# A change to a kernel

A Trainium2 kernel in Tile for eight cores. Each change is traced through the code before it is run; then its result is given, and at the end why.

## The inputs

From the reference program:

~~~python
kernel_name = 'mk_seq_postln_d1_jaxref_r8_4fed11'
~~~

The reference program's inputs, by name, type and shape, before any split over the cores:

~~~text
L0_attn_x: bfloat16 [4, 512, 256]
L0_attn_W_in: bfloat16 [256, 512]
L0_attn_conv_w: bfloat16 [256, 256, 4]
L0_attn_conv_b: bfloat16 [256]
L0_attn_W_x: bfloat16 [256, 160]
L0_attn_W_dt: bfloat16 [128, 256]
L0_attn_b_dt: bfloat16 [256]
L0_attn_A_log: bfloat16 [256, 16]
L0_attn_D: bfloat16 [256]
L0_attn_W_out: bfloat16 [256, 256]
L0_ffn_w_router: bfloat16 [256]
L0_ffn_wq: bfloat16 [256, 2048]
L0_ffn_bq: bfloat16 [2048]
L0_ffn_wk: bfloat16 [256, 1024]
L0_ffn_bk: bfloat16 [1024]
L0_ffn_wv: bfloat16 [256, 1024]
L0_ffn_bv: bfloat16 [1024]
L0_ffn_wo: bfloat16 [2048, 256]
L0_ffn_w_gate: bfloat16 [256, 1024]
L0_ffn_w_up: bfloat16 [256, 1024]
L0_ffn_w_down: bfloat16 [1024, 256]
L0_ffn_ln1_w: bfloat16 [256]
L0_ffn_ln2_w: bfloat16 [256]
~~~

## The kernel

This version passes the check below.

~~~python
import math
import numpy as np
import concourse.bass as bass
from concourse import mybir
from concourse.libnrt import PhysicalAddress, get_dma_mask_from_physical, logical_to_physical_core_id
F32, F16, BF, U32 = mybir.dt.float32, mybir.dt.float16, mybir.dt.bfloat16, mybir.dt.uint32
A = mybir.AluOpType
AF = mybir.ActivationFunctionType
X = mybir.AxisListType.X
EIGHT = ("core_a", "core_b", "hbm")
def input_shard_spec():
    return {
        "L0_attn_x": (("core_a", "core_b"), None, None),
        "L0_attn_W_dt": (None, "hbm"),
        "L0_attn_b_dt": ("hbm",),
        "L0_attn_A_log": ("hbm", None),
        "L0_attn_D": ("hbm",),
        "L0_ffn_wq": (None, EIGHT),
        "L0_ffn_bq": (EIGHT,),
        "L0_ffn_wk": (None, EIGHT),
        "L0_ffn_bk": (EIGHT,),
        "L0_ffn_wv": (None, EIGHT),
        "L0_ffn_bv": (EIGHT,),
    }
C_I, C_Z, C_IOTA, C_IOTB, C_TCOL, C_BAT, C_I2 = 0, 128, 376, 440, 504, 508, 516
C_END = 580
CH = [(0, 128), (128, 256), (384, 128)]
def _const16():
    p = np.arange(128)
    c = np.zeros((128, C_END), np.float32)
    c[:, C_I:C_I + 128] = np.eye(128)
    c[p, C_Z + 120 + p // 16] = 1.0
    c[:, C_IOTA:C_IOTA + 64] = np.arange(64)[None, :]
    c[:, C_IOTB:C_IOTB + 64] = 511 - 2 * np.arange(64)[None, :]
    c[:, C_TCOL:C_TCOL + 4] = p[:, None] + 128 * np.arange(4)[None, :]
    c[:, C_I2:C_I2 + 64] = (p[:, None] % 64 == np.arange(64)[None, :])
    c[:, C_BAT:C_BAT + 8] = 512 * (np.arange(8) // 2)[None, :]
    return c.astype(np.float16)
def _trig():
    inv = 1.0 / 10000.0 ** (np.arange(0, 128, 2, dtype=np.float32) / np.float32(128))
    ang = np.arange(512, dtype=np.float32)[:, None] * inv.astype(np.float32)
    return np.concatenate([np.cos(ang), np.cos(ang), np.sin(ang), np.sin(ang)], -1).astype(np.float16)
def kernel(tc, ins, outs):
    nc = tc.nc
    ve, sc, pe, gp, sp = nc.vector, nc.scalar, nc.tensor, nc.gpsimd, nc.sync
    out = outs[0][:, :, :].flatten_outer_dims()
    W = {k: ins[k][tuple(slice(None) for _ in ins[k].shape)] for k in ins}
    cst_d = nc.inline_tensor(_const16(), name="cst16")
    eye_d = nc.inline_tensor(np.eye(128, dtype=np.float32), name="eye32")
    trig_d = nc.inline_tensor(_trig(), name="trig16")
    ENG = mybir.EngineType
    with (
        tc.sbuf_pool(name="w", bufs=1) as wp,
        tc.sbuf_pool(name="t", bufs=2) as tp,
        tc.psum_pool(name="ps", bufs=1) as pp,
    ):
        def psum(tag, bufs):
            return pp.tile([128, 512], F32, tag=tag, bufs=bufs, name=f"ps_{tag}")
        def psA():
            return psum("A", 2)
        def psB():
            return psum("B", 4)
        def psO():
            return psum("O", 1)
        def T(shape, dt, name):
            return wp.tile(list(shape), dt, name=name)
        yall0 = T([128, 8, CH[0][1]], F16, "yall0")
        yp = {c: T([128, CH[c][1]], F16, f"yp{c}") for c in (1, 2)}
        ball = [T([128, 8, 128 if n_ == 128 else 256], BF, f"ball{c}") for c, (_, n_) in enumerate(CH)]
        xg = T([128, 8, 130], F16, "xg")
        aall = T([128, 8, 64], BF, "aall")
        fall = T([128, 2, 256], BF, "fall")
        xn = T([128, 4, 256], BF, "xn")
        cw = T([128, 2, 1024], BF, "cw")
        cst = T([128, C_END], F16, "cst")
        win = T([128, 2, 512], BF, "win")
        wx = T([128, 2, 160], BF, "wx")
        wdt = T([128, 128], BF, "wdt")
        wout = T([128, 2, 256], BF, "wout")
        rowsL = T([32, 128], BF, "rowsL")
        alog = T([128, 2, 16], BF, "alog")
        cbr = T([128, 256], BF, "cbr")
        bvr = T([128, 128], BF, "bvr")
        dbc = T([128, 128], BF, "dbc")
        I32 = T([128, 128], F32, "I32")
        wrb = T([128, 256], BF, "wrb")
        zz = T([128, 256], F16, "zz")
        ve.memset(zz[:], 0.0)
        bdr2 = T([128, 2, 2, 64], BF, "bdr2")
        ve.memset(cbr[:], 0.0)
        ve.memset(bdr2[:], 0.0)
        ve.memset(bvr[:], 0.0)
        onesr = T([128, 256], F16, "onesr")
        ve.memset(onesr[:], 1.0)
        ve.memset(rowsL[:], 0.0)
        cwv = W["L0_attn_conv_w"].rearrange("(h o) i k -> h o (i k)", h=2)
        xv = W["L0_attn_x"][0].rearrange("(i p) c -> p i c", p=128)
        winv = W["L0_attn_W_in"].rearrange("(h p) c -> p h c", p=128)
        sp.dma_start(out=cst[:, 0:C_I + 128], in_=cst_d[:, 0:C_I + 128])
        sc.dma_start(out=xn[:, 0, :], in_=xv[:, 0, :])
        sc.dma_start(out=cw[:, 0, :], in_=cwv[0])
        sp.dma_start(out=win[:, :, 0:256], in_=winv[:, :, 0:256])
        sp.dma_start(out=cw[:, 1, :], in_=cwv[1])
        sc.preload_act_table_set("natural_log_exp_and_others")
        for j in range(2):
            gp.dma_start(out=alog[64 * j:64 * j + 64], in_=W["L0_attn_A_log"].rearrange("(s p) n -> p s n", p=64))
        gp.dma_start(out=cbr[0:1, :], in_=W["L0_attn_conv_b"][None, :])
        gp.dma_start(out=bdr2[0:1], in_=W["L0_attn_b_dt"].rearrange("(z c) -> z c", z=2)[None, :, None, :].to_broadcast([1, 2, 2, 64]))
        sp.dma_start(out=xn[:, 1:3, :], in_=xv[:, 1:3, :])
        sp.dma_start(out=cst[:, C_I + 128:], in_=cst_d[:, C_I + 128:])
        sp.dma_start(out=wx[:], in_=W["L0_attn_W_x"].rearrange("(h p) c -> p h c", p=128))
        sp.dma_start(out=wdt[:], in_=W["L0_attn_W_dt"][:, :])
        sp.dma_start(out=dbc[:], in_=W["L0_attn_D"][None, :].to_broadcast([128, 128]))
        sp.dma_start(out=xn[:, 3, :], in_=xv[:, 3, :])
        sp.dma_start(out=win[:, :, 256:512], in_=winv[:, :, 256:512])
        sp.dma_start(out=wout[:], in_=W["L0_attn_W_out"].rearrange("(h p) c -> p h c", p=128))
        sp.dma_start(out=I32[:], in_=eye_d[:])
        sp.dma_start(out=wrb[:], in_=W["L0_ffn_w_router"][None, :].to_broadcast([128, 256]))
        row_src = [("L0_ffn_bq", 2), ("L0_ffn_bk", 1), ("L0_ffn_ln1_w", 2), ("L0_ffn_ln2_w", 2), ("L0_ffn_w_router", 2)]
        r0 = {}
        n = 0
        for name, k in row_src:
            r0[name] = n
            sp.dma_start(out=rowsL[n:n + k, :], in_=W[name].rearrange("(k c) -> k c", c=128))
            n += k
        sp.dma_start(out=bvr[0:1, :], in_=W["L0_ffn_bv"][None, :])
        G = T([128, 4, 512], F16, "G")
        sp.dma_start(out=G[:, :, 256:512], in_=trig_d.rearrange("(i p) c -> p i c", p=128))
        wqk = T([128, 2, 3, 128], BF, "wqk")
        wv_ = T([128, 2, 128], BF, "wv_")
        wo = T([128, 16, 256], BF, "wo")
        wg = T([128, 2, 1024], BF, "wg")
        wu = T([128, 2, 1024], BF, "wu")
        wd = T([128, 8, 256], BF, "wd")
        sp.dma_start(out=wqk[:, :, 0:2, :], in_=W["L0_ffn_wq"].rearrange("(h p) (a c) -> p h a c", p=128, a=2))
        sp.dma_start(out=wqk[:, :, 2, :], in_=W["L0_ffn_wk"].rearrange("(h p) c -> p h c", p=128))
        sp.dma_start(out=wv_[:], in_=W["L0_ffn_wv"].rearrange("(h p) c -> p h c", p=128))
        sp.dma_start(out=wo[:], in_=W["L0_ffn_wo"].rearrange("(j p) c -> p j c", p=128))
        sp.dma_start(out=wg[:], in_=W["L0_ffn_w_gate"].rearrange("(h p) c -> p h c", p=128))
        sp.dma_start(out=wu[:], in_=W["L0_ffn_w_up"].rearrange("(h p) c -> p h c", p=128))
        sp.dma_start(out=wd[:], in_=W["L0_ffn_w_down"].rearrange("(j p) c -> p j c", p=128))
        I16 = cst[:, C_I:C_I + 128]
        pid_v = ve.partition_id()
        half_v = ve.snap(pid_v % 2)
        pid_p = pe.partition_id()
        half_p = pe.snap(pid_p % 2)
        oth_p = pe.snap(1 - pid_p % 2)
        bat_p = pe.snap((pid_p // 2) * 2)
        pid_g = gp.partition_id()
        half_g = gp.snap(pid_g % 2)
        def const(v, name):
            t = T([128, 1], F32, name)
            gp.memset(t[:], v)
            return t
        eps5 = const(1e-5, "eps5")
        eps6 = const(1e-6, "eps6")
        epsr = const(1e-11, "epsr")
        epsb = const(2.5e-11, "epsb")
        ones16 = T([128, 128], F16, "ones16")
        gp.memset(ones16[:], 1.0)
        for c in (1, 2):
            gp.memset(yp[c][:], 0.0)
        gp.memset(fall[:], 0.0)
        cT = T([128, 2, 4, 256], F16, "cT")
        cwr = cw[:].rearrange("p h (i k) -> p h i k", k=4)
        E16 = T([128, 2048], F16, "E16")
        EA = T([128, 2048], BF, "EA")
        a32 = T([128, 2, 16], F32, "a32")
        ah = T([128, 2, 16], BF, "ah")
        D2 = T([128, 2, 512], F16, "D2")
        wdt2 = T([128, 2, 2, 64], BF, "wdt2")
        xs = T([128, 2, 512], F16, "xs")
        wxB = T([128, 2, 2, 128], F16, "wxB")
        diagD = T([128, 128], F16, "diagD")
        xT = T([128, 2, 512], BF, "xT")
        xcp = T([128, 2, 516], F16, "xcp")
        gp.memset(xcp[:, :, 0:3], 0.0)
        u = T([128, 2, 512], F16, "u")
        BC = T([128, 2, 512], F16, "BC")
        du = T([128, 512], F16, "du")
        sr = T([128, 512], F16, "sr")
        dAr = {k: [T([128, k, 512 // k + 2], F32, f"dA{k}_{j}") for j in range(4)] for k in (2, 4)}
        bur = {k: [T([128, k, 512 // k + 2], F16, f"bu{k}_{j}") for j in range(4)] for k in (2, 4)}
        HH = [T([128, 16, n_ + 2], F16, f"HH{c}") for c, (_, n_) in enumerate(CH)]
        st = T([128, 4, 6], F32, "st")
        mv = T([128, 4, 2], F32, "mv")
        ow = T([128, 4], F32, "ow")
        lv = T([128, 3, 4], F32, "lv")
        dl = T([128, 2, 4], F32, "dl")
        sg = T([128, 4], F32, "sg")
        nbg = T([128, 4], F32, "nbg")
        rstd = T([128, 4], F32, "rstd")
        rc = T([128, 2, 4], F32, "rc")
        junk = T([128, 4, 256], F32, "junk")
        score = T([128, 4], F32, "score")
        wrf = T([128, 256], F32, "wrf")
        sw = T([128, 1], F32, "sw")
        PX = T([128, 4, 32], F16, "PX")
        vecs = T([128, 32], F32, "vecs")
        vrot = T([128, 32], F32, "vrot")
        wrot = T([128, 2, 3, 128], BF, "wrot")
        rrot = T([32, 128], BF, "rrot")
        wrc = T([128, 2], F16, "wrc")
        iot = T([128, 2, 32], F16, "iot")
        iot4 = T([128, 4, 32], F16, "iot4")
        cnt = T([128, 4, 2], F32, "cnt")
        scale = 1.0 / math.sqrt(128.0)
        scr = T([128, 4], F16, "scr")
        tcol = T([128, 4], F16, "tcol")
        def vec(name, k=0):
            j = r0[name] + k
            return vecs[:, j:j + 1]
        def v2(ap, n):
            return ap[:, 0:2 * n].rearrange("p (h t) -> p h t", h=2)
        def evict(eng, dst, src):
            if eng is sc:
                sc.activation(dst, src, AF.Copy)
            else:
                ve.tensor_copy(dst, src)
        def warm(k, n):
            ps = psB()
            for _ in range(k):
                pe.matmul(ps[:, 0:n], zz[:, 0:128], zz[:, 0:n], start=True, stop=True)
        def conv_weights(oh):
            for ih in range(2):
                ps = psB()
                for k in range(4):
                    pe.matmul(ps[:, k * 128:(k + 1) * 128], cwr[:, oh, ih * 128:(ih + 1) * 128, k], I16, start=True, stop=True)
                evict(sc if ih == 0 else ve, cT[:, ih, :, oh * 128:(oh + 1) * 128], ps[:].rearrange("p (k o) -> p k o", k=4))
        def f1(c, eng, bank=psA):
            t0, n = CH[c]
            ps = bank()
            for h in range(2):
                for i in range(n // 128):
                    pe.matmul(ps[:, h * n + i * 128:h * n + (i + 1) * 128], xn[:, t0 // 128 + i, h * 128:(h + 1) * 128], I16, start=True, stop=True)
            evict(eng, xT[:, :, t0:t0 + n], v2(ps, n))
        def f2(c, bank=psA):
            t0, n = CH[c]
            ps = bank()
            for o in range(2):
                for h in range(2):
                    pe.matmul(ps[:, o * n:(o + 1) * n], win[:, h, o * 128:(o + 1) * 128], xT[:, h, t0:t0 + n], start=(h == 0), stop=(h == 1))
            return lambda eng: evict(eng, xcp[:, :, 3 + t0:3 + t0 + n], v2(ps, n))
        def conv_mms(c, ps):
            t0, n = CH[c]
            for o in range(2):
                first = True
                for h in range(2):
                    for k in range(4):
                        pe.matmul(ps[:, o * n:(o + 1) * n], cT[:, h, k, o * 128:(o + 1) * 128], xcp[:, h, t0 + k:t0 + k + n], start=first, stop=False)
                        first = False
                        yield
                pe.matmul(ps[:, o * n:(o + 1) * n], cbr[:, o * 128:(o + 1) * 128], onesr[:, 0:n], start=False, stop=True)
                yield
        def run(gen, k=99):
            for _ in range(k):
                if next(gen, 1):
                    return
        def silu_a(ps, w, tag):
            e = tp.tile([128, w], F32, tag=tag, name=tag)
            sc.activation(e[:], ps[:, 0:w], AF.Exp, scale=-1.0)
            sc.activation(e[:], e[:], AF.Ln, bias=1.0)
            sc.activation(e[:], e[:], AF.Exp, scale=-1.0)
            return e
        def f3u(c, ps, e):
            t0, n = CH[c]
            ve.tensor_tensor(u[:, :, t0:t0 + n], v2(ps, n), v2(e, n), A.mult)
            return lambda: sc.activation(xs[:, :, t0:t0 + n], v2(ps, n), AF.Copy)
        def f4(c, eng):
            t0, n = CH[c]
            sl = slice(t0, t0 + n)
            ps = psA()
            pb = (psB if c == 0 else psA)()[:, 0:2 * n]
            for h in range(2):
                pe.matmul(ps[:, 0:n], wx[:, h, 0:128], u[:, h, sl], start=(h == 0), stop=(h == 1))
            dt = tp.tile([128, 256], F16, tag="dt", name="dt")
            evict(eng, dt[:, 0:n], ps[:, 0:n])
            def bc_mm():
                for z in range(2):
                    for h in range(2):
                        pe.matmul(pb[:, z * n:(z + 1) * n], wxB[:, h, z, :], u[:, h, sl], start=(h == 0), stop=(h == 1))
            def wdt_mm():
                for z in range(2):
                    o = ps[:, z * n:(z + 1) * n]
                    pe.matmul(o, wdt2[:, z].rearrange("p j c -> p (j c)"), dt[:, 0:n], start=True, stop=False)
                    pe.matmul(o, bdr2[:, z].rearrange("p j c -> p (j c)"), onesr[:, 0:n], start=False, stop=True)
            p = tp.tile([128, 512], F32, tag="p", name="p")
            def softplus():
                sp_exp()
                sp_ln()
            def sp_exp():
                sc.activation(p[:, 0:2 * n], ps[:, 0:2 * n], AF.Exp)
            def sp_ln():
                sc.activation(p[:, 0:2 * n], p[:, 0:2 * n], AF.Ln, bias=1.0)
            def bc():
                sc.activation(BC[:, :, sl], pb.rearrange("p (h t) -> p h t", h=2), AF.Copy)
            def fin():
                ve.scalar_tensor_tensor(D2[:, :, sl], v2(p, n), 20.0, v2(ps, n), A.min, A.max)
                for z in range(2):
                    q = slice(64 * z, 64 * z + 64)
                    ve.tensor_tensor(du[q, sl], D2[q, z, sl], u[q, bass.ds(half_v, 1), sl].rearrange("p a t -> p (a t)"), A.mult)
            return bc_mm, wdt_mm, (sp_exp, sp_ln) if c == 1 else softplus, bc, fin
        def gate(t0, n):
            sl = slice(t0, t0 + n)
            ps = psA()
            for h in range(2):
                pe.matmul(ps[:, 0:n], win[:, h, bass.ds(half_p * 128 + 256, 128)], xT[:, h, sl], start=(h == 0), stop=(h == 1))
            e = silu_a(ps, n, f"eg{n}")
            return lambda: ve.tensor_tensor(sr[:, sl], ps[:, 0:n], e[:], A.mult)
        ybank = psum("Y", 1)
        units = []
        for c, (_, n_) in enumerate(CH):
            units += [(c, g, 512 // n_) for g in range(0, 16, 512 // n_)]
        first = {c: min(i for i, w in enumerate(units) if w[0] == c) for c in range(3)}
        pdu = {}
        dub_ = {}
        hcs = {}
        def ring(i):
            c, g0, k = units[i]
            return dAr[k][i % 4], bur[k][i % 4]
        def bcast(i):
            c, g0, k = units[i]
            t0, n = CH[c]
            sl = slice(t0, t0 + n)
            pd, pu = psB(), psB()
            pdu[i] = (pd, pu)
            for j in range(k):
                g = g0 + j
                pe.matmul(pd[:, j * n:(j + 1) * n], EA[:, g * 128:(g + 1) * 128], D2[:, g // 8, sl], start=True, stop=True)
            for j in range(k):
                g = g0 + j
                pe.matmul(pu[:, j * n:(j + 1) * n], E16[:, g * 128:(g + 1) * 128], du[:, sl], start=True, stop=True)
        on_pool = (3, 11)
        direct = (0, 1)
        def dub_act(i):
            pd, pu = pdu[i]
            if i in direct:
                dub_[i] = pu
            else:
                dub = tp.tile([128, 512], F16, tag="dub", bufs=4, name="dub")
                dub_[i] = dub
                sc.activation(dub[:], pu[:], AF.Copy)
        def da_act(i):
            c, g0, k = units[i]
            sc.activation(ring(i)[0][:, :, 2:], pdu[i][0][:].rearrange("p (j t) -> p j t", j=k), AF.Exp)
        def act(i):
            dub_act(i)
            da_act(i)
        def bu(i):
            c, g0, k = units[i]
            t0, n = CH[c]
            (gp if i in on_pool else ve).tensor_tensor(ring(i)[1][:, :, 2:], dub_[i][:].rearrange("p (j t) -> p j t", j=k),
                             BC[:, 0:1, t0:t0 + n].to_broadcast([128, k, n]), A.mult)
        def carry(i):
            c, g0, k = units[i]
            if c:
                gp.tensor_copy(ring(i)[1][:, :, 1], HH[c - 1][:, g0:g0 + k, CH[c - 1][1] + 1])
        def scan(i):
            c, g0, k = units[i]
            f = lambda ap: ap.rearrange("p j t -> p (j t)")
            dA, bu_ = ring(i)
            ve.tensor_tensor_scan(f(HH[c][:, g0:g0 + k, :]), f(dA[:]), f(bu_[:]), 0.0, A.mult, A.add)
        def hc(i, eng=None):
            c, g0, k = units[i]
            t0, n = CH[c]
            h = tp.tile([128, 512], F16, tag="hc", bufs=6, name="hc")
            hcs[i] = h
            (eng or gp).tensor_tensor(h[:].rearrange("p (j t) -> p j t", j=k), HH[c][:, g0:g0 + k, 2:],
                                      BC[:, 1:2, t0:t0 + n].to_broadcast([128, k, n]), A.mult)
        def nsum(i):
            c, g0, k = units[i]
            t0, n = CH[c]
            y = ybank[:, t0:t0 + n]
            if g0 == 0:
                pe.matmul(y, diagD[:], u[:, bass.ds(half_p, 1), t0:t0 + n].rearrange("p a t -> p (a t)"), start=True, stop=False)
            for j in range(k):
                g = g0 + j
                pe.matmul(y, cst[:, C_Z + 120 - 8 * g:C_Z + 248 - 8 * g], hcs[i][:, j * n:(j + 1) * n], start=False, stop=(g == 15))
        def fetch(i):
            bcast(i)
            act(i)
        def prep(i):
            bu(i)
            carry(i)
        def step(i, hc_eng=None, lag=4, ahead=2):
            if ahead and i + ahead < len(units):
                fetch(i + ahead)
                if i + ahead in on_pool:
                    prep(i + ahead)
            if i + 1 < len(units) and i + 1 not in on_pool:
                prep(i + 1)
            if i - lag >= 0:
                nsum(i - lag)
            scan(i)
            hc(i, hc_eng)
        def late_prep():
            ve.reduce_sum(sw[:], wrb[:], axis=X)
            gp.tensor_scalar(sw[:], sw[:], -1.0 / 256, None, A.mult)
            sc.activation(wrf[:], wrb[:], AF.Identity, bias=sw[:])
            gp.tensor_scalar(rrot[:, 0:64], rowsL[:, 64:128], -1.0, 1.0, A.mult, A.mult)
            gp.tensor_copy(rrot[:, 64:128], rowsL[:, 0:64])
            ps = psA()
            pe.matmul(ps[:, 0:32], rowsL[:], I16[0:32, 0:32], start=True, stop=True)
            pe.matmul(ps[:, 32:64], rrot[:], I16[0:32, 0:32], start=True, stop=True)
            sc.activation(vecs[:], ps[:, 0:32], AF.Copy)
            sc.activation(vrot[:], ps[:, 32:64], AF.Copy)
            j = r0["L0_ffn_bq"]
            gp.tensor_scalar(vecs[:, j:j + 2], vecs[:, j:j + 2], scale, None, A.mult)
            gp.tensor_scalar(vrot[:, j:j + 2], vrot[:, j:j + 2], scale, None, A.mult)
            gp.tensor_copy(wrc[:], vecs[:, r0["L0_ffn_w_router"]:r0["L0_ffn_w_router"] + 2])
            for z in range(2):
                gp.tensor_copy(iot[:, z, :], cst[:, bass.ds(half_g * 32 + (C_IOTB if z else C_IOTA), 32)])
            gp.tensor_tensor(tcol[:], cst[:, C_TCOL:C_TCOL + 4], cst[:, bass.ds(C_BAT + pid_g, 1)].to_broadcast([128, 4]), A.add)
            for t in range(4):
                gp.tensor_copy(iot4[:, t, :], iot[:, 0 if t in (0, 3) else 1, :])
        def late_prep2():
            sc.activation(wrot[:, :, :, 0:64], wqk[:, :, :, 64:128], AF.Copy, scale=-1.0)
            sc.activation(wrot[:, :, :, 64:128], wqk[:, :, :, 0:64], AF.Copy)
        shared = [yall0[:], yp[1][:], yp[2][:], ball[0][:], ball[1][:], ball[2][:], xg[:], aall[:], fall[:]]
        with tc.collective(replica_groups=[list(range(8))], sems=9, shared_outs=shared) as cc:
            S = cc.sems
            def p2p(body):
                for arm in tc.SwitchCoreId([ENG.Pool], n=256):
                    r = arm.logical % 8
                    par = arm.node_id_4 & 1
                    def send(dst, src, to, sem):
                        pd = logical_to_physical_core_id(arm.logical - r + to, par, trn_type="TRN2")
                        pa = PhysicalAddress.from_phys(pd)
                        cc.remote_dma(dst, src, remote_sem=sem, pid=pa.pnc, routing_id=pa.rid,
                                      dma_engine_mask=get_dma_mask_from_physical(arm.pa.phys, pd))
                    def inc(frm):
                        ps_ = logical_to_physical_core_id(arm.logical - r + frm, par, trn_type="TRN2")
                        return bin(get_dma_mask_from_physical(ps_, arm.pa.phys)).count("1")
                    body(r, send, inc)
            def make_yg(c):
                t0, n = CH[c]
                yg = T([128, n], F16, f"yg{c}")
                ve.tensor_tensor(yg[:], ybank[:, t0:t0 + n], sr[:, t0:t0 + n], A.mult)
                return yg
            def send_y0():
                yg = make_yg(0)
                i = cc.remote_dma_broadcast_einops(yall0[:], yg[:], remote_sem=S[0], repeat="R p f -> S p R f")
                cc.wait_inc(S[0], i, acquire=[yall0[:]])
            def swap_y(c):
                yg = make_yg(c)
                sem = {1: S[1], 2: S[5]}[c]
                def swap(r, send, inc):
                    send(yp[c][:], yg[:], r ^ 1, sem)
                    cc.wait_inc(sem, inc(r ^ 1), acquire=[yp[c][:]])
                p2p(swap)
                return yg
            pso = {}
            def post_pre(c):
                t0, n = CH[c]
                nt = n // 128
                tt = t0 // 128
                ps = psO() if c == 1 else psA()
                pso[c] = ps
                pe.matmul(ps[:, 0:nt * 256], I16, xn[:, tt:tt + nt, :].rearrange("p i f -> p (i f)"), start=True, stop=False)
                for i in range(nt):
                    o = ps[:, i * 256:(i + 1) * 256]
                    for h in range(2):
                        pe.matmul(o[:, h * 128:(h + 1) * 128], xs[:, h, t0 + i * 128:t0 + (i + 1) * 128], I16, start=False, stop=False)
            def post_y0():
                o = pso[0][:, 0:256]
                for h in range(2):
                    pe.matmul(o, yall0[:, bass.ds(bat_p + h, 1), :].rearrange("p a t -> p (a t)"), wout[:, h, :], start=False, stop=(h == 1))
            def post_y(c, y, which, last):
                nt = CH[c][1] // 128
                for i in range(nt):
                    pe.matmul(pso[c][:, i * 256:(i + 1) * 256], y[:, i * 128:(i + 1) * 128],
                              wout[:, bass.ds(which, 1), :].rearrange("p a f -> p (a f)"), start=False, stop=(last and i == nt - 1))
            def tiles(c):
                t0, n = CH[c]
                return [(t0 // 128 + i, pso[c][:, i * 256:(i + 1) * 256]) for i in range(n // 128)]
            def cols(c):
                t0, n = CH[c]
                return slice(t0 // 128, (t0 + n) // 128)
            def moments(c):
                for t, o in tiles(c):
                    ve.bn_stats(st[:, t, :], o)
                for t, o in tiles(c):
                    ve.bn_aggr(mv[:, t, :], st[:, t, :])
            def stats(cs_):
                cs = slice(cols(cs_[0]).start, cols(cs_[-1]).stop)
                sc.activation(lv[:, 0, cs], mv[:, cs, 1], AF.Ln, bias=eps5[:])
                sc.activation(rstd[:, cs], lv[:, 0, cs], AF.Exp, scale=-0.5)
                for c in cs_:
                    for t, o in tiles(c):
                        ve.tensor_tensor_reduce(out=junk[:, t], in0=o, in1=wrf[:], op0=A.mult, op1=A.add,
                                                accum_out=ow[:, t:t + 1], scale=1.0, scalar=0.0)
                ve.tensor_tensor(score[:, cs], ow[:, cs], rstd[:, cs], A.mult)
                sc.activation(lv[:, 1, cs], mv[:, cs, 1], AF.Ln, scale=1.0 + 1e-6, bias=epsr[:])
                sc.activation(sg[:, cs], lv[:, 1, cs], AF.Exp, scale=-0.5)
                ve.scalar_tensor_tensor(nbg[:, cs], mv[:, cs, 0], -1.0, sg[:, cs], A.mult, A.mult)
            def rows(c):
                for t, o in tiles(c):
                    sc.activation(G[:, t, 0:256], o, AF.Identity, scale=sg[:, t:t + 1], bias=nbg[:, t:t + 1])
            def row_factors():
                sc.activation(lv[:, 2, :], mv[:, :, 1], AF.Ln, scale=1.0 + 2.5e-6, bias=epsb[:])
                gp.tensor_tensor(dl[:, 0, :], lv[:, 0, :], lv[:, 1, :], A.subtract)
                gp.tensor_tensor(dl[:, 1, :], lv[:, 2, :], lv[:, 1, :], A.subtract)
                sc.activation(rc[:], dl[:], AF.Exp, scale=-0.5)
            def post_base(c):
                base = tp.tile([128, 2, 256], BF, tag="base", bufs=3, name="base")
                for i, (t, o) in enumerate(tiles(c)):
                    gp.tensor_scalar(base[:, i, :], G[:, t, 0:256], rc[:, 1, t:t + 1], 1.0, A.mult, A.mult)
                if CH[c][1] == 128:
                    mineb = tp.tile([128, 128], BF, tag="minebh", name="minebh")
                    gp.tensor_copy(mineb[:], base[:, 0, bass.ds(half_g * 128, 128)])
                else:
                    mineb = tp.tile([128, 256], BF, tag="mineb", name="mineb")
                    gp.tensor_copy(mineb[:], base[:, bass.ds(half_g, 1), :].rearrange("p a f -> p (a f)"))
                t0, n = CH[c]
                i = cc.remote_dma_broadcast_einops(ball[c][:], mineb[:], remote_sem=S[2 + c], repeat="R p f -> S p R f")
                cc.wait_inc(S[2 + c], i, acquire=[ball[c][:]])
            def store_base(c, after):
                def dma(o, i):
                    d = sp.dma_start(out=o, in_=i)
                    tc.add_manual_dep(d.ins, after.ins.name, mybir.DependencyInfo(mybir.DependencyClass.Sync, mybir.DependencyReason.DATA),
                                      reason="the stores start behind the exchange")
                t0, n = CH[c]
                ov = out.rearrange("(b t) f -> t b f", b=4)
                if n == 128:
                    dma(ov[t0:t0 + 128], ball[c][:].rearrange("p (b h) f -> p b (h f)", b=4))
                else:
                    for h in range(2):
                        dma(ov[t0 + h * 128:t0 + (h + 1) * 128], ball[c][:].rearrange("p (b h) f -> p h b f", b=4)[:, h])
            jk = T([128, 512], BF, "jk")
            jk2 = T([128, 512], BF, "jk2")
            P = T([128, 4, 32], F16, "P")
            rk = T([128, 4], F32, "rk")
            gp.memset(cnt[:], 0.0)
            def spread(bank, t):
                pe.matmul(bank[:, t * 128:(t + 1) * 128], score[:, t:t + 1].to_broadcast([128, 128]), I32[:], start=True, stop=True)
            def count(t, a, b, z):
                if t in (0, 3):
                    ve.tensor_scalar(jk[:, a:b], (psSa if a < 384 else psSc)[:, a:b], score[:, t:t + 1], 0.0, A.is_gt, A.add, accum_out=cnt[:, t, z:z + 1])
                else:
                    sc.activation(jk2[:, a:b], (psSb if a < 384 else psSd)[:, a:b], AF.Sign, scale=-1.0, bias=score[:, t:t + 1], accum_out=cnt[:, t, z:z + 1])
            fin = T([32, 256], BF, "fin")
            idx = T([128, 2], U32, "idx")
            def tail():
                psG, psT, psX = psB(), psB(), psA()
                for k in (2, 3, 0, 1):
                    for t in range(4):
                        dst = psG[:, k * 32:(k + 1) * 32] if k < 2 else psT[:, (k - 2) * 32:(k - 1) * 32]
                        pe.matmul(dst, G[:, t, k * 128:(k + 1) * 128], P[:, t, :], start=(t == 0), stop=(t == 3))
                for t in range(4):
                    pe.matmul(psT[0:32, 64:65], P[:, t, :], tcol[:, t:t + 1], start=(t == 0), stop=(t == 3))
                pay = T([128, 130], F16, "pay")
                gp.memset(pay[:, 128:130], 0.0)
                for h in range(2):
                    ve.tensor_scalar(pay[:, 32 * h:32 * h + 32], psG[:, 32 * h:32 * h + 32], vec("L0_ffn_ln1_w", h), None, A.mult)
                sc.activation(pay[:, 64:128], psT[:, 0:64], AF.Copy)
                sc.activation(pay[0:32, 128:129], psT[0:32, 64:65], AF.Copy)
                i = cc.remote_dma_broadcast_einops(xg[:], pay[:], remote_sem=S[6], repeat="R p f -> S p R f")
                cc.wait_inc(S[6], i, acquire=[xg[:]])
                row_factors()
                post_base(0)
                ve.tensor_tensor(PX[:], P[:], rc[:, 0, :, None].to_broadcast([128, 4, 32]), A.mult)
                warm(5, 256)
                for h in range(2):
                    for t in range(4):
                        pe.matmul(psX[:, h * 32:(h + 1) * 32], G[:, t, h * 128:(h + 1) * 128], PX[:, t, :], start=(t == 0), stop=(t == 3))
                xo = T([128, 2, 32], F16, "xo")
                ve.tensor_copy(xo[:].rearrange("p h t -> p (h t)"), psX[:, 0:64])
                gcol = T([128, 2], F32, "gcol")
                gc16 = T([128, 2], F16, "gc16")
                for q in range(4):
                    gp.tensor_copy(gcol[32 * q:32 * q + 32, :], xg[0:32, bass.ds(q, 2, step=4), 128])
                gp.tensor_copy(gc16[:], gcol[:])
                hT = [xg[:, :, 32 * h:32 * h + 32] for h in range(2)]
                cos = xg[:, :, 64:96]
                sin = xg[:, :, 96:128]
                cs2 = xg[:, :, 64:128].rearrange("p r (z s) -> p z r s", z=2)
                v3 = lambda ap: ap.rearrange("p (r s) -> p r s", r=8)
                v32 = lambda ap: ap.rearrange("p z (r s) -> p z r s", r=8)
                rope = T([128, 3, 256], F16, "rope")
                t1 = T([128, 3, 2, 256], F16, "t1")
                qb = T([128, 2, 2, 256], F16, "qb")
                hcc = T([128, 2, 256], F16, "hcc")
                mask = T([128, 2, 128], F16, "mask")
                gp.tensor_copy(hcc[:].rearrange("p h (r s) -> p h r s", r=8), xg[:, :, 0:64].rearrange("p r (h s) -> p h r s", h=2))
                proj = {}
                psm = psA()
                for a in (2, 0, 1):
                    ps = psB()
                    proj[a] = ps
                    for z, w in ((0, wqk), (1, wrot)):
                        for h in range(2):
                            pe.matmul(v3(ps[:, z * 256:(z + 1) * 256]), w[:, h, a, :], hT[h], start=(h == 0), stop=(h == 1))
                    if a == 0:
                        for j in range(2):
                            pe.matmul(psm[:, j * 128:(j + 1) * 128], gc16[:, j:j + 1].to_broadcast([128, 128]), I16, start=True, stop=True)
                    j = r0["L0_ffn_bq"] + a
                    if a < 2:
                        for z, b in ((0, vecs), (1, vrot)):
                            sc.activation(qb[:, a, z, :], ps[:, z * 256:(z + 1) * 256], AF.Identity, scale=scale, bias=b[:, j:j + 1])
                psv = psB()
                vt = T([128, 2, 128], BF, "vt")
                for i in range(2):
                    for h in range(2):
                        pe.matmul(psv[:, i * 128:(i + 1) * 128], hcc[:, h, i * 128:(i + 1) * 128], wv_[:, h, :], start=(h == 0), stop=False)
                    pe.matmul(psv[:, i * 128:(i + 1) * 128], onesr[:, 0:128], bvr[:], start=False, stop=True)
                sc.activation(vt[:].rearrange("p i f -> p (i f)"), psv[:, 0:256], AF.Copy)
                jk_ = r0["L0_ffn_bk"]
                ve.scalar_tensor_tensor(v3(t1[:, 2, 0, :]), v3(proj[2][:, 0:256]), vecs[:, jk_:jk_ + 1], cos, A.add, A.mult)
                ve.scalar_tensor_tensor(v3(t1[:, 2, 1, :]), v3(proj[2][:, 256:512]), vrot[:, jk_:jk_ + 1], sin, A.add, A.mult)
                ve.tensor_tensor(rope[:, 2, :], t1[:, 2, 0, :], t1[:, 2, 1, :], A.add)
                for a in range(2):
                    ve.tensor_tensor(v32(t1[:, a]), v32(qb[:, a]), cs2, A.mult)
                    if a == 0:
                        for j in range(2):
                            ve.tensor_scalar(mask[:, j, :], psm[:, j * 128:(j + 1) * 128], gcol[:, j:j + 1], -60000.0, A.is_gt, A.mult)
                gp.tensor_copy(idx[:], gcol[:])
                for c in (1, 2):
                    post_base(c)
                nmx = T([128, 4], BF, "nmx")
                pT = T([128, 2, 384], BF, "pT")
                attn = T([128, 8, 2, 32], BF, "attn")
                rs = T([128, 2, 256], F32, "rs")
                k_ = lambda i: rope[:, 2, i * 128:(i + 1) * 128]
                def qk(a):
                    ps = psB()
                    for z in range(2):
                        pe.matmul(ps[:, 0:128], t1[:, a, z, 0:128], k_(0), start=(z == 0), stop=False)
                    pe.matmul(ps[:, 0:128], I16, mask[:, 0, :], start=False, stop=True)
                    for z in range(2):
                        pe.matmul(ps[:, 128:384], t1[:, a, z, 128:256], rope[:, 2, :], start=(z == 0), stop=False)
                    pe.matmul(ps[:, 256:384], I16, mask[:, 1, :], start=False, stop=True)
                    ve.tensor_tensor(rope[:, a, :], t1[:, a, 0, :], t1[:, a, 1, :], A.add)
                    for i, (o, n_) in enumerate(((0, 128), (128, 256))):
                        ve.reduce_max(nmx[:, 2 * a + i:2 * a + i + 1], ps[:, o:o + n_], axis=X, negate=True)
                def kq(a):
                    ps = psB()
                    pe.matmul(ps[:, 0:256], k_(0), rope[:, a, :], start=True, stop=False)
                    pe.matmul(ps[:, 0:128], mask[:, 0, :], I16, start=False, stop=False)
                    pe.matmul(ps[:, 256:384], k_(1), rope[:, a, 128:256], start=False, stop=False)
                    pe.matmul(ps[:, 256:384], mask[:, 1, :], I16, start=False, stop=False)
                    return ps
                def soft(a, ps):
                    for o, qq in ((0, 0), (128, 1), (256, 1)):
                        pe.matmul(ps[:, o:o + 128], nmx[:, 2 * a + qq:2 * a + qq + 1].to_broadcast([128, 128]), I16, start=False, stop=(o == 256))
                    sc.activation(pT[:, a, :], ps[:, 0:384], AF.Exp)
                qk(0)
                qk(1)
                kq0 = kq(0)
                soft(0, kq0)
                kq1 = kq(1)
                soft(1, kq1)
                pv, pss = {}, {}
                for a in range(2):
                    pss[a] = psA()
                    for lhs0, lhs1, ps in ((ones16[:], ones16[:], pss[a]), (vt[:, 0, :], vt[:, 1, :], None)):
                        if ps is None:
                            ps = pv[a] = psB()
                        pe.matmul(ps[:, 0:256], lhs0, pT[:, a, 0:256], start=True, stop=False)
                        pe.matmul(ps[:, 128:256], lhs1, pT[:, a, 256:384], start=False, stop=True)
                    sc.activation(rs[:, a, :], pss[a][:, 0:256], AF.Ln)
                    sc.activation(rs[:, a, :], rs[:, a, :], AF.Exp, scale=-1.0)
                    ve.tensor_tensor(attn[:, :, a, :], pv[a][:, 0:256].rearrange("p (s t) -> p s t", s=8),
                                     rs[:, a, :].rearrange("p (s t) -> p s t", s=8), A.mult)
                i = cc.remote_dma_broadcast_einops(aall[:], attn[:].rearrange("p s a t -> p s (a t)"), remote_sem=S[7], rearrange="R p S f -> S p R f")
                cc.wait_inc(S[7], i, acquire=[aall[:]])
                warm(3, 256)
                psg = psA()
                for h in range(2):
                    pe.matmul(psg[0:32, 256:257], xo[:, h, :], wrc[:, h:h + 1], start=(h == 0), stop=(h == 1))
                for h in range(2):
                    pe.matmul(psg[0:32, h * 128:(h + 1) * 128], xo[:, h, :], I16, start=True, stop=True)
                gc = T([32, 2], F32, "gc")
                sc.activation(gc[:, 0:1], psg[0:32, 256:257], AF.Exp, scale=-1.0)
                sc.activation(gc[:, 0:1], gc[:, 0:1], AF.Ln, bias=1.0)
                sc.activation(gc[:, 0:1], gc[:, 0:1], AF.Exp, scale=-1.0)
                warm(9, 256)
                av = aall[:].rearrange("p r (a t) -> p (r a) t", a=2)
                psx = psB()
                for h in range(2):
                    pe.matmul(psx[:, h * 32:(h + 1) * 32], I16, xo[:, h, :], start=True, stop=False)
                    for j in range(16):
                        pe.matmul(psx[:, h * 32:(h + 1) * 32], wo[:, j, h * 128:(h + 1) * 128], av[:, j, :], start=False, stop=(j == 15))
                x1 = T([128, 64], F16, "x1")
                sq2 = T([128, 64], F16, "sq2")
                sq_ = sc.activation(sq2[:], psx[:, 0:64], AF.Square)
                ve.tensor_copy(x1[:], psx[:, 0:64])
                ps = psA()
                warm(3, 256)
                for h in range(2):
                    pe.matmul(ps[:, 0:32], ones16[:], sq2[:, h * 32:(h + 1) * 32], start=(h == 0), stop=(h == 1))
                warm(5, 256)
                r2 = T([128, 32], F32, "r2")
                sc.activation(r2[:], ps[:, 0:32], AF.Ln, scale=1.0 / 256, bias=eps6[:])
                sc.activation(r2[:], r2[:], AF.Exp, scale=-0.5)
                for c in range(3):
                    store_base(c, sq_)
                xw = T([128, 2, 32], F32, "xw")
                for h in range(2):
                    ve.tensor_scalar(xw[:, h, :], x1[:, h * 32:(h + 1) * 32], vec("L0_ffn_ln2_w", h), None, A.mult)
                h2 = T([128, 2, 32], BF, "h2")
                ve.tensor_tensor(h2[:], xw[:], r2[:, None, :].to_broadcast([128, 2, 32]), A.mult)
                ve.tensor_scalar(gc[:, 1:2], gc[:, 0:1], -1.0, 2.0, A.mult, A.add)
                v0 = T([32, 256], F32, "v0")
                ve.tensor_scalar(v0[:], psg[0:32, 0:256], gc[:, 1:2], None, A.mult)
                pg, pu = psB(), psB()
                for w, ps in ((wg, pg), (wu, pu)):
                    for j in range(8):
                        for h in range(2):
                            pe.matmul(ps[:, j * 32:(j + 1) * 32], w[:, h, j * 128:(j + 1) * 128], h2[:, h, :], start=(h == 0), stop=(h == 1))
                psF = psO()
                Fv = psF[0:32, 0:256]
                for h in range(2):
                    pe.matmul(psF[0:32, h * 128:(h + 1) * 128], x1[:, h * 32:(h + 1) * 32], I16, start=(h == 0), stop=False)
                eg = T([128, 256], F32, "eg")
                sc.activation(eg[:], pg[:, 0:256], AF.Exp, scale=-1.0)
                sc.activation(eg[:], eg[:], AF.Ln, bias=1.0)
                sc.activation(eg[:], eg[:], AF.Exp, scale=-1.0)
                gs = T([128, 256], F32, "gs")
                ve.tensor_copy(gs[:], pg[:, 0:256])
                ag = T([128, 256], F32, "ag")
                ve.tensor_tensor(ag[:], pu[:, 0:256], gs[:], A.mult)
                warm(9, 256)
                actm = T([128, 8, 32], BF, "actm")
                ve.tensor_tensor(actm[:].rearrange("p j t -> p (j t)"), ag[:], eg[:], A.mult)
                for j in range(8):
                    pe.matmul(Fv, actm[:, j, :], wd[:, j, :], start=False, stop=(j == 7))
                vv = T([32, 256], F32, "vv")
                ve.scalar_tensor_tensor(vv[:], Fv, gc[:, 0:1], v0[:], A.mult, A.add)
                fs = T([32, 6], F32, "fs")
                fm = T([32, 2], F32, "fm")
                ve.bn_stats(fs[:], vv[:])
                ve.bn_aggr(fm[:], fs[:])
                fr = T([32, 1], F32, "fr")
                sc.activation(fr[:], fm[:, 1:2], AF.Ln, bias=eps5[0:32, :])
                sc.activation(fr[:], fr[:], AF.Exp, scale=-0.5)
                ve.tensor_scalar(fin[:], vv[:], fm[:, 0:1], fr[:], A.subtract, A.mult)
            def selectors(eng, k, what):
                i3 = I16[:, k * 32:(k + 1) * 32, None].to_broadcast([128, 32, 16])
                for w in what:
                    if w == 2:
                        eng.tensor_copy(E16[:, k * 512:(k + 1) * 512].rearrange("p (a b) -> p a b", b=16), i3)
                    else:
                        i2 = cst[:, C_I2 + (k % 2) * 32:C_I2 + (k % 2) * 32 + 32, None].to_broadcast([128, 32, 16])
                        eng.tensor_tensor(EA[:, k * 512:(k + 1) * 512].rearrange("p (a b) -> p a b", b=16), i2,
                                          ah[:, k // 2:k // 2 + 1, :].to_broadcast([128, 32, 16]), A.mult)
            gp.tensor_copy(scr[:, 1:2], zz[:, bass.ds(half_g, 1)])
            for k in (4, 2):
                for j in range(4):
                    gp.memset(dAr[k][j][:, :, 0:2], 0.0)
                    gp.memset(bur[k][j][:, :, 0:2], 0.0)
            with tc.manual_schedule(engines={ENG.PE, ENG.DVE, ENG.Activation}):
                warm(10, 256)
                psw = psB()
                pe.matmul(psw[:, 0:1], zz[:, 0:128], zz[:, bass.ds(half_p, 1)], start=True, stop=True)
                warm(3, 256)
                ve.tensor_copy(scr[:, 0:1], zz[:, bass.ds(half_v, 1)])
                sc.activation(a32[:], alog[:], AF.Exp)
                f1(0, ve)
                conv_weights(0)
                x0c = f2(0)
                x0c(ve)
                warm(2, 256)
                conv_weights(1)
                f1(1, sc, psB)
                ps0 = psA()
                cv0 = conv_mms(0, ps0)
                run(cv0, 9)
                for j in range(2):
                    ve.tensor_copy(wdt2[:, :, j, :], wdt[:].rearrange("p (z c) -> p z c", z=2))
                ve.tensor_scalar(a32[:], a32[:], 1e30, -1.0, A.min, A.mult)
                ve.tensor_copy(ah[:], a32[:])
                ve.tensor_tensor(ah[64:128], a32[64:128], ah[64:128], A.subtract)
                selectors(gp, 0, (2,))
                for h in range(2):
                    gp.tensor_copy(wxB[:, h].rearrange("p z (a b) -> p z a b", b=16),
                                   wx[:, h, 128:160].rearrange("p (z b) -> p z b", z=2)[:, :, None, :].to_broadcast([128, 2, 8, 16]))
                selectors(gp, 1, (2, 0))
                gp.tensor_tensor(diagD[:], I16, dbc[:], A.mult)
                selectors(gp, 2, (2, 0))
                selectors(gp, 3, (2, 0))
                run(cv0)
                x1c = f2(1, psB)
                e0 = silu_a(ps0, 256, "e256")
                x1c(ve)
                f3u(0, ps0, e0)()
                ps1 = psO()
                cv1 = conv_mms(1, ps1)
                run(cv1, 2)
                bm0, wdt0, sp0, bc0, fin0 = f4(0, ve)
                selectors(ve, 0, (0,))
                run(cv1, 4)
                wdt0()
                sp0()
                bm0()
                bc0()
                fin0()
                run(cv1)
                e1 = tp.tile([128, 512], F32, tag="e512", name="e512")
                sc.activation(e1[:], ps1[:], AF.Exp, scale=-1.0)
                fetch(0)
                bu(0)
                sc.activation(e1[:], e1[:], AF.Ln, bias=1.0)
                sc.activation(e1[:], e1[:], AF.Exp, scale=-1.0)
                fetch(1)
                scan(0)
                hc(0)
                fetch(2)
                x1s = f3u(1, ps1, e1)
                bu(1)
                bu(2)
                bm1, wdt1, sp1, bc1, fin1 = f4(1, sc)
                bm1()
                bc1()
                scan(1)
                hc(1)
                wdt1()
                sp1[0]()
                bcast(3)
                dub_act(3)
                sp1[1]()
                da_act(3)
                x1s()
                scan(2)
                hc(2)
                bu(3)
                fin1()
                scan(3)
                hc(3)
                fetch(4)
                prep(4)
            with tc.manual_schedule(engines={ENG.PE}):
                f1(2, sc)
                fetch(5)
                x2c = f2(2)
                x2c(sc)
                step(4)
                ps2 = psA()
                run(conv_mms(2, ps2))
                e2 = silu_a(ps2, 256, "e256")
                x2s = f3u(2, ps2, e2)
                step(5)
                x2s()
                step(6)
                bm2, wd2, sp2, bc2, fin2 = f4(2, sc)
                bm2()
                step(7)
                wd2()
                sp2()
                bc2()
                fin2()
                step(8)
                g0 = gate(0, 384)
                step(9)
                g0()
                step(10)
                g1 = gate(384, 128)
                send_y0()
                g1()
                step(11, ve)
                fetch(14)
                prep(13)
                scan(12)
                hc(12)
                nsum(8)
                nsum(9)
                fetch(15)
                prep(14)
                scan(13)
                hc(13)
                nsum(10)
                nsum(11)
                yg1 = swap_y(1)
                post_pre(0)
                post_y0()
                nsum(12)
                late_prep()
                late_prep2()
                post_pre(1)
                post_pre(2)
                post_y(1, yg1, half_p, False)
            with tc.manual_schedule(engines={ENG.PE, ENG.DVE, ENG.Activation, ENG.Pool}):
                prep(15)
                scan(14)
                hc(14)
                nsum(13)
                scan(15)
                hc(15, ve)
                moments(0)
                nsum(14)
                nsum(15)
                yg2 = swap_y(2)
                post_y(2, yg2, half_p, False)
                stats((0,))
                post_y(1, yp[1], oth_p, True)
                moments(1)
                rows(0)
                warm(2, 256)
                post_y(2, yp[2], oth_p, True)
                moments(2)
                psSa, psSb, psSc, psSd = psB(), psB(), psB(), psB()
                spread(psSa, 0)
                spread(psSb, 0)
                warm(4, 256)
                stats((1, 2))
                for t in (1, 2):
                    spread(psSa, t)
                for t in (1, 2):
                    spread(psSb, t)
                rows(1)
                spread(psSc, 3)
                spread(psSd, 3)
                count(0, 0, 384, 0)
                count(1, 0, 384, 0)
                count(2, 0, 384, 0)
                count(3, 0, 384, 0)
                count(3, 384, 512, 1)
                count(0, 384, 512, 1)
                warm(8, 256)
                count(1, 384, 512, 1)
                count(2, 384, 512, 1)
                rows(2)
                ve.tensor_tensor(rk[:], cnt[:, :, 0], cnt[:, :, 1], A.add)
                ve.tensor_tensor(P[:], iot4[:], rk[:, :, None].to_broadcast([128, 4, 32]), A.is_equal)
                tail()
            def collect(r, send, inc):
                q = 32 * (r % 4)
                send(fall[q:q + 32, r // 4, :], fin[:], 0, S[8])
                if r == 0:
                    cc.wait_inc(S[8], sum(inc(k) for k in range(8)), acquire=[fall[:]])
            p2p(collect)
        scat = [gp.indirect_dma_start(out[:, :], bass.IndirectOffsetOnAxis(ap=idx[:, j:j + 1], axis=0), fall[:, j, :], None) for j in range(2)]
        tc.declare_no_dep(scat[1].ins, scat[0].ins, reason="the two scatters write different rows")
~~~

## The check

Each version is built for the chip and then run in the instruction-level simulator with its race detector on. The run must end, and the outputs must be finite and agree with the reference within bounds. A version can fail by a data race, a semaphore race, a deadlock, NaN or inf, wrong values, a read of memory that it has not written, or a refusal by the build. The simulator fills memory that was never written with NaN and refuses most reads of bytes that still belong to an earlier tile. Tile gives a tile its slot at its first write; tiles of one tag take their slots in the order in which the code first writes them, while other ready work may be reordered; a deadlock over slots is found when the kernel is built. The race detector takes semaphore waits and drains, with what follows from them, as order. Queue order serves between TensorE's matmuls and transposes, except in the row-tile case below; on another engine it does not order a compute instruction's write after an earlier compute instruction's read, whatever the distance. It also counts as data races, when nothing orders them, two engines on one PSUM bank and 32-partition quadrant, reads included; two matmuls from different row tiles of one tiling mode into one bank and quadrant; and two Pool instructions in which different Q7 cores both read or both write the same 16 partitions, the cores being counted from each operand's start partition. A wait on an engine's compute instruction covers its earlier compute instructions. Most reads of SBUF or PSUM bytes last written under another tensor's name are refused, padding included.

## Change 1, to the kernel above

~~~diff
--- before.py
+++ after.py
@@ -330,7 +330,7 @@
             for j in range(k):
                 g = g0 + j
                 pe.matmul(pu[:, j * n:(j + 1) * n], E16[:, g * 128:(g + 1) * 128], du[:, sl], start=True, stop=True)
-        on_pool = (3, 11)
+        on_pool = (3, 7, 11)
         direct = (0, 1)
         def dub_act(i):
             pd, pu = pdu[i]
@@ -873,8 +873,6 @@
                 post_pre(0)
                 post_y0()
                 nsum(12)
-                late_prep()
-                late_prep2()
                 post_pre(1)
                 post_pre(2)
                 post_y(1, yg1, half_p, False)
@@ -882,6 +880,8 @@
                 prep(15)
                 scan(14)
                 hc(14)
+                late_prep()
+                late_prep2()
                 nsum(13)
                 scan(15)
                 hc(15, ve)
~~~

### Trace

1. Hunks in order.
   - Hunk 1: `on_pool = (3, 11)` becomes `(3, 7, 11)`. Unit 7's `bu` moves from DVE to Pool. It touches `bur[2][3]`, a `dub` tile (tag `dub`, 4 slots) and BC.
   - Hunk 2: `late_prep()` and `late_prep2()` leave the block with `engines={ENG.PE}`, where they stood between `nsum(12)` and `post_pre(1)`.
   - Hunk 3: the same calls enter the four-engine manual block, after `hc(14)` and before `nsum(13)`. They touch PSUM tag `A` (2 slots), sw, wrf, rrot, vecs, vrot, wrc, iot, iot4, tcol and wrot.

2. Unit numbering: c=0 has n=128, k=4, so units 0 to 3. c=1 has n=256, k=2, so units 4 to 11. c=2 gives units 12 to 15. Unit 7 is (1, 6, 2), and its ring slot is 7 % 4 = 3 in the k=2 sets. Units 4, 5 and 6 take slots 0, 1 and 2, so unit 7 is the first user of `bur[2][3]` after its memset; unit 11 is the next.

3. Is unit 7 prepared exactly once? In `step(5)`, i + ahead = 7: `fetch(7)`, then `prep(7)` because 7 is in on_pool. In `step(6)`, i + 1 = 7 is skipped by `i + 1 not in on_pool`. `scan(7)` follows in `step(7)`. Units 6, 8 and 12 are still prepared by the ordinary branch, and `step(9)` still prepares 11. The count closes.

4. Is the Pool operand legal? 7 is not in `direct = (0, 1)`, so `dub_[7]` is the SBUF fp16 tile filled by `sc.activation(dub[:], pu[:], AF.Copy)`. BC and `bur` are in SBUF too. The skill's PSUM page bars GpSimd from PSUM, and no PSUM operand appears here.

5. Data for the early `prep(7)`: `carry(7)` reads `HH[0][:, 6:8, 129]`, written by `scan(1)`. BC columns 128 to 383 come from `bc1()`. Both are issued in the first manual block. `dub` allocations run 2, 3, 4, 5, 6, 7, so unit 7 follows unit 3 in its slot, and `bu(3)` was issued earlier. Hunk 1 closes without a fault.

6. Now the moved calls. `late_prep` contains `ps = psA()`, two matmuls into `ps[:, 0:32]` and `ps[:, 32:64]`, and the two activations that read them into vecs and vrot. `psA` is `psum("A", 2)`. Who holds the two slots when those matmuls come up? PE is manually scheduled in both blocks, so inside each block its order is the code's order.

7. Tag `A` sequence in the changed code, from the gates on: `gate(0, 384)`, `gate(384, 128)`, then `post_pre(0)` (`ps = psO() if c == 1 else psA()`, so A), `post_pre(1)` (O), `post_pre(2)` (A), and then `late_prep` (A). The gate tiles are last read by `g0()` and `g1()`, issued earlier. So pso[0] and pso[2] take both slots, and the `late_prep` tile needs one of them freed.

8. When is pso[0] freed? Its readers come through `tiles(0)`: `moments(0)`, `stats((0,))` (the tensor_tensor_reduce on `o`) and `rows(0)` (ScalarE activation of `o`). All three are issued after `late_prep` in the new order. pso[2] lasts longer still: `post_y(2, yg2, ...)`, `moments(2)`, `stats((1, 2))` and `rows(2)`.

9. Can another engine run ahead and free pso[0]? The block now names PE, DVE, Activation and Pool as manual, so each keeps code order. On ACT, `sc.activation(vecs[:], ps[:, 0:32], AF.Copy)` precedes `rows(0)`. The vecs activation needs the `late_prep` matmul; that matmul needs the slot of pso[0]; the slot needs `rows(0)`, which stands behind the vecs activation. The cycle closes on ACT alone.

10. PE shows a second cycle: `nsum(14)`, `nsum(15)`, `post_y(2, ...)` and everything after it sit behind the blocked matmul, so pso[2] cannot be finished or released either. DVE's `moments(0)` can run, but it does not release pso[0] by itself.

11. Was the earlier position free of this? There `late_prep` came after `post_pre(0)` but before `post_pre(2)`: its tile took the second slot, the two copies to vecs and vrot released it, and `post_pre(2)` then took it. The move swaps the order of those two tiles.

12. Could spare banks help? Tags A 2, B 4, O 1 and Y 1 make 8 tiles of [128, 512] F32, 2 KiB per partition each. The skill's PSUM page gives 8 banks per partition, so none is left, and the tag is limited to two slots in any case.

13. Other effects of the move: wrf is written before `stats((0,))`, and vecs and iot4 before the tail, so no unwritten read arises from the order.

14. Weighing: the Pool move for unit 7 holds. The slot cycle on tag `A` is certain on every schedule, since the tag's order of first writes fixes the two holders and the manual order fixes their last uses behind `late_prep`'s tile, and it is met at build time. The forecast is a deadlock over PSUM slots.

Verdict before the run: it deadlocks (chance of passing: 3 in 100).

### Result

The version deadlocked.

~~~text
concourse.bass_interp.DeadlockException: Deadlock detected!
Tile ps_A_1365 (needed by I-1366, InstMatmult from kernel.py::403) is waiting for a slot of tag 'A' of pool 'ps' (bufs=2); all of that tag's slots are held by ps_A_1329, ps_A_1346.
If the tiles on a line above must be live at the same time, raise bufs= for their tag or give some of them another tag.
Core 0, ins I-1367, InstMatmult from kernel.py::404 deadlocked waiting for instruction I-1366, InstMatmult from kernel.py::403 to start in instruction I-1367
Core 0, ins I-1368, InstActivation from kernel.py::405 deadlocked waiting for instruction I-1367, InstMatmult from kernel.py::404 to complete in instruction I-1368
Core 0, ins I-1368, InstActivation from kernel.py::405 deadlocked waiting for instruction I-1366, InstMatmult from kernel.py::403 to complete in instruction I-1368
Core 0, ins I-1369, InstActivation from kernel.py::406 deadlocked waiting for instruction I-1367, InstMatmult from kernel.py::404 to complete in instruction I-1369
Core 0, ins I-1369, InstActivation from kernel.py::406 deadlocked waiting for instruction I-1368, InstActivation from kernel.py::405 to start in instruction I-1369
Core 0, ins I-1370, InstTensorScalarPtr from kernel.py::408 deadlocked waiting for instruction I-1368, InstActivation from kernel.py::405 to complete in instruction I-1370
Core 0, ins I-1371, InstTensorScalarPtr from kernel.py::409 deadlocked waiting for instruction I-1369, InstActivation from kernel.py::406 to complete in instruction I-1371
Core 0, ins I-1371, InstTensorScalarPtr from kernel.py::409 deadlocked waiting for instruction I-1370, InstTensorScalarPtr from kernel.py::408 to start in instruction I-1371
Core 0, ins I-1372, InstTensorCopy from kernel.py::410 deadlocked waiting for instruction I-1368, InstActivation from kernel.py::405 to complete in instruction I-1372
Core 0, ins I-1372, InstTensorCopy from kernel.py::
~~~

## Trying a fix

Steps 7 to 9 found it: `ps_A_1365` is `late_prep`'s tile, ps_A_1329 and ps_A_1346 are pso[0] and pso[2]; I-1366 and I-1367 are its matmuls, I-1368 and I-1369 its copies. The tile needs a slot outside tag `A`; tag `B` frees its slots through earlier activations.

~~~diff
--- before.py
+++ after.py
@@ -400,5 +400,5 @@
             gp.tensor_scalar(rrot[:, 0:64], rowsL[:, 64:128], -1.0, 1.0, A.mult, A.mult)
             gp.tensor_copy(rrot[:, 64:128], rowsL[:, 0:64])
-            ps = psA()
+            ps = psB()
             pe.matmul(ps[:, 0:32], rowsL[:], I16[0:32, 0:32], start=True, stop=True)
             pe.matmul(ps[:, 32:64], rrot[:], I16[0:32, 0:32], start=True, stop=True)
~~~

Tag `B` may still hold the four tiles of units 14 and 15, but `dub_act` and `da_act` of both were issued earlier and wait for nothing in `late_prep`. Its copies to vecs and vrot then free the slot before `psSa` to `psSd` need all four. The bank total stays 8. The remaining risk is a second fault from the four-engine order or from unit 7 on Pool; neither shows a cycle. Chance of passing: 88 in 100.

The patched version passed the check.

The run confirms that the patched version builds and passes with unit 7 on Pool and both late calls in the four-engine block; it was not run on a chip. It does not test the Pool hunk alone. The patch cures the fault for the check: the slot cycle is gone, and no part of the change is given up. The try says that the tile needs a slot outside tag `A`; that is too strong. With `post_pre(2)` moved behind `late_prep()`, the tile could take the second slot of tag `A` and give it back first; that version was not run.

## Why change 1 failed

The deciding rule is that a tile takes its slot at its first write and returns it only after its last use. Where no other slot of the tag can come free, a reader that manual order places behind the waiting tile's own users can never free that slot. The taking at the first write comes from the check's text, the two holders from the message, the engine order from `tc.manual_schedule`.

Before the change, `late_prep` stood ahead of `post_pre(2)`, so its tile took the second "A" slot and gave it back after two copies.

On a chip. The build stops while the instructions are being ordered, so no program exists and nothing reaches a chip.

The trace in hindsight. The forecast of a deadlock was right. Steps 7 to 9 decided it, and they hold.

Step 10 leaves out that DVE stalls as well: `swap_y(2)` calls `make_yg(2)`, which needs the blocked `nsum(13)`, `nsum(14)` and `nsum(15)` and stands before `stats((0,))`. The patched version keeps `(3, 7, 11)`, which agrees with steps 3 to 5, and keeps the moved calls, which agrees with step 13.

To carry over. When a helper that takes a PSUM tile is moved within manually ordered code, list the tiles of its tag in order of first write at the new place, and check that, where no slot is free, the last use of at least one holder does not wait for the helper's first write.
